# A change to a kernel

A Trainium2 kernel in raw Bass. Each change is traced through the code before it is run; then its result is given, and at the end why.

## The inputs

From the reference program:

~~~python
kernel_name = 'mk_perceiver_d4_seqx_r4_acc3f0'
~~~

The reference program's inputs, by name, type and shape:

~~~text
x: float32 [1, 128, 256]
ctx_768: float32 [1, 12544, 192]
L0_xattn_Wq: float32 [256, 256]
L0_xattn_bq: float32 [256]
L0_xattn_Wk: float32 [192, 256]
L0_xattn_bk: float32 [256]
L0_xattn_Wv: float32 [192, 256]
L0_xattn_bv: float32 [256]
L0_xattn_Wo: float32 [256, 256]
L0_xattn_bo: float32 [256]
L0_attn_Wq: float32 [256, 256]
L0_attn_Wk: float32 [256, 256]
L0_attn_Wv: float32 [256, 256]
L0_attn_Wproj: float32 [256, 256]
L0_attn_lq1: float32 [16]
L0_attn_lk1: float32 [16]
L0_attn_lq2: float32 [16]
L0_attn_lk2: float32 [16]
L0_ffn_w1: float32 [8, 256, 1024]
L0_ffn_b1: float32 [8, 1024]
L0_ffn_w2: float32 [8, 1024, 256]
L0_ffn_b2: float32 [8, 256]
L1_xattn_W_d2v: float32 [256, 192]
L1_xattn_b_d2v: float32 [256]
L1_xattn_W_img: float32 [256, 256]
L1_xattn_b_img: float32 [256]
L1_xattn_W_txt: float32 [256, 256]
L1_xattn_b_txt: float32 [256]
L1_xattn_W_att0: float32 [128, 256]
L1_xattn_b_att0: float32 [128]
L1_xattn_W_att1: float32 [128, 256]
L1_xattn_b_att1: float32 [128]
L1_xattn_W_f1: float32 [1024, 512]
L1_xattn_b_f1: float32 [1024]
L1_xattn_W_f2: float32 [256, 1024]
L1_xattn_b_f2: float32 [256]
L1_attn_W0: float32 [256, 256]
L1_attn_A_init: float32 [256, 8]
L1_attn_B_init: float32 [8, 256]
L1_attn_log_lr: float32 [256]
L1_attn_Wq: float32 [256, 256]
L1_attn_Wk: float32 [256, 256]
L1_attn_Wv: float32 [256, 256]
L1_attn_Wo: float32 [256, 256]
L1_attn_Wg: float32 [256, 256]
L1_attn_ln_g: float32 [256]
L1_attn_ln_b: float32 [256]
L1_attn_ls_g: float32 [256]
L1_ffn_gamma: float32 [256]
L1_ffn_beta: float32 [256]
L1_ffn_w_q: float32 [2048, 256]
L1_ffn_keys: float32 [8, 64, 2, 128]
L1_ffn_key_in: float32 [4096, 256]
L1_ffn_key_out: float32 [4096, 256]
L2_xattn_w_q: float32 [256, 1024]
L2_xattn_w_k: float32 [192, 1024]
L2_xattn_w_v: float32 [192, 1024]
L2_xattn_w_o: float32 [1024, 256]
L2_xattn_b_o: float32 [256]
L2_attn_W_q: float32 [256, 256]
L2_attn_b_q: float32 [256]
L2_attn_W_k: float32 [256, 256]
L2_attn_b_k: float32 [256]
L2_attn_W_v: float32 [256, 256]
L2_attn_b_v: float32 [256]
L2_attn_W_o: float32 [256, 256]
L2_attn_b_o: float32 [256]
L2_ffn_w_router: float32 [256]
L2_ffn_w_block: float32 [256, 256]
L3_xattn_Wq: float32 [256, 256]
L3_xattn_bq: float32 [256]
L3_xattn_Wkv: float32 [512, 192]
L3_xattn_bkv: float32 [512]
L3_xattn_Wo: float32 [256, 256]
L3_xattn_bo: float32 [256]
L3_attn_w_qkv: float32 [256, 3072]
L3_attn_w_out: float32 [1024, 256]
L3_attn_b_out: float32 [256]
L3_ffn_Wq: float32 [16, 256, 64]
L3_ffn_Wk: float32 [16, 256, 64]
L3_ffn_Wv: float32 [16, 8, 256, 64]
L3_ffn_Wo: float32 [16, 8, 64, 256]
L3_ffn_Wsel_v: float32 [16, 8, 256]
L3_ffn_Wsel_o: float32 [16, 8, 256]
L3_ffn_ln1_g: float32 [256]
L3_ffn_ln1_b: float32 [256]
L3_ffn_ln2_g: float32 [256]
L3_ffn_ln2_b: float32 [256]
L3_ffn_W1: float32 [256, 1024]
L3_ffn_b1: float32 [1024]
L3_ffn_W2: float32 [1024, 256]
L3_ffn_b2: float32 [256]
~~~

## The kernel

This version passes the check below. Parts that the changes do not touch are left out, as marked.

~~~python
import numpy as np
import concourse.bass as bass
from concourse import mybir
from contextlib import ExitStack
F32, BF16, F16 = mybir.dt.float32, mybir.dt.bfloat16, mybir.dt.float16
U32, I32 = mybir.dt.uint32, mybir.dt.int32
ALU = mybir.AluOpType
ACT = mybir.ActivationFunctionType
AX = mybir.AxisListType.X
T, C = 128, 256
NKV, CKV = 12544, 192
TILES = NKV // 128
CHUNK = 448
CHUNKS = NKV // CHUNK
RING = 4
PACK = 3 * 128 + CKV + 2
H = 16
# ... lines 18 to 20 left out
LAMBDA_INIT = 0.8 - 0.6 * float(np.exp(-0.3 * 4))
def columns(sizes):
    at, out = 0, {}
    for name, n in sizes:
        out[name] = (at, n)
# ... lines 26 to 32 stand in the diff
            ("b_d2v", 2), ("b_img", 2), ("b_txt", 256), ("b_att0", 1), ("b_att1", 1), ("r_att0", 128),
            ("r_att1", 128), ("b_f1", 1024), ("b_f2", 256)],
    "l1a": [("w0", 512), ("wq", 512), ("wk", 512), ("wv", 512), ("wo", 512), ("wg", 512), ("a", 16), ("b", 256),
            ("loglr", 256), ("lng", 256), ("lnb", 256), ("lsg", 256)],
    "l1f": [("wq", 4096), ("keys", 1024), ("gamma", 2), ("beta", 2)],
# ... lines 38 to 50 stand in the diff
WA_COLS = max(W_AT[k][1] for k in LAYERS[0::2])
WB_COLS = max(W_AT[k][1] for k in LAYERS[1::2])
TERN = 8704 - 4096
WA_COLS = max(WA_COLS, 8704)
assert W_AT["l1a"][1] <= TERN
BIG = NKV * 2
class Steps:
    def __init__(self, eng, name, sems, known, found):
        self.eng, self.name, self.sems, self.known, self.found = eng, name, sems, known, found
# ... lines 60 to 62 left out
    def sig(self, step=None):
        self.n += 1
        if step is not None:
            assert (self.layer, self.name, step) not in self.found, step
            self.found[(self.layer, self.name, step)] = self.n
        return self.sems[(self.layer, self.name)], 1
    def own(self):
        return self.sems[(self.layer, self.name)], self.n
    def at(self, engine, step, layer=None):
        layer = layer or self.layer
        if self.known is not None:
            assert (layer, engine, step) in self.known, (layer, engine, step)
        return self.sems[(layer, engine)], (self.known or {}).get((layer, engine, step), 1)
    def link(self, ins, step=None):
        ins.then_inc(*self.sig(step))
        self.eng.wait_ge(*self.own())
def bc(ap, axis, n):
    v = ap.unsqueeze(axis)
    shape = list(v.shape)
    shape[axis] = n
    return v.broadcast_to(shape)
def heads(ap, h):
    return ap.rearrange("p (h d) -> p h d", h=h)
def program(nc, d, upto, known, found):
    ctx = ExitStack()
    with ctx:
        def sb(name, shape, dt=F32):
            return ctx.enter_context(nc.sbuf_tensor(name, shape, dt))
        def sem(name):
            return ctx.enter_context(nc.semaphore(name))
        sp = act = dve = pe = pool = None
# ... lines 94 to 96 left out
        big = sb("big", [128, BIG])
        x = sb("x", [128, C])
        xn = sb("xn", [128, C])
        xnT = sb("xnT", [128, 2, 128])
        tmp = sb("tmp", [128, C])
        sm = sb("sm", [128, 96])
        ps = ctx.enter_context(nc.psum_tensor("ps", [128, 8, 512], F32))
        psf = ps[:, :, :].rearrange("p b n -> p (b n)")
        bigb = big[:, :].bitcast(BF16)
        def K(name, rows=128):
            a, n = C_AT[name]
            return consts[0:rows, a:a + n]
        ident = K("ident")
        def W(layer, name):
            a, n = W_AT[layer][0][name]
            return (wa if LAYERS.index(layer) % 2 == 0 else wb)[:, a:a + n]
        def Wk(layer, name, k):
            return W(layer, name).rearrange("p (k n) -> p k n", k=k)
        sems = {(l, e): sem(f"{l}_{e}_steps") for l in layers for e in ("pe", "act", "dve", "pool")}
        loaded = {l: sem(f"{l}_weights_loaded") for l in layers}
        consts_loaded, x_loaded, stored = sem("consts_loaded"), sem("x_loaded"), sem("out_stored")
        block = ctx.enter_context(nc.Block())
        def norm_dve(S, src, dst, groups, width, eps, tag, centre=True, col=0):
# ... lines 120 to 133 left out
        def norm_pool(S, groups, tag, col=0):
# ... lines 135 to 138 left out
        def enter_dve(S):
            norm_dve(S, x[:, :], xn[:, :], 1, C, 1e-5, "xn")
            S.eng.wait_ge(*S.at("pe", "xnT"))
            S.link(nc.vector.tensor_copy(xnT[:, :, :], ps[:, 0, 0:256].rearrange("p (c t) -> p c t", c=2)), "xnT")
        def transposes(dst, src, n, w=128):
# ... lines 144 to 146 left out
        def enter_pe(S):
            S.eng.wait_ge(*S.at("dve", "xn"))
            transposes(ps[:, 0, :], xn[:, :], 2).then_inc(*S.sig("xnT"))
            S.eng.wait_ge(*S.at("dve", "xnT"))
        def mm(out, pairs):
            for i, (a, b) in enumerate(pairs):
                last = nc.tensor.matmul(out, a, b, start=(i == 0), stop=(i == len(pairs) - 1))
            return last
        def leave_dve(S, out_ps, bias, also=None):
# ... lines 156 to 168 left out
        def softmax_act(S, s, tag):
            S.eng.wait_ge(*S.at("dve", tag + "_shifted"))
            nc.scalar.activation(s, s, ACT.Exp).then_inc(*S.sig(tag + "_exp"))
        XA = {"l0x": dict(dh=16, nm=2, scale=0.25, clip=True, n=0),
              "l2x": dict(dh=64, nm=8, scale=0.125, clip=False, n=1),
              "l3x": dict(dh=16, nm=2, scale=0.25, clip=False, n=2)}
        chunk_in = [sem(f"ctx_chunk_loaded{i}") for i in range(2)]
        tile_in = [sem(f"ctx_tile_loaded{i}") for i in range(RING)]
        group_in, group_hi, group_lo, group_stored = (sem("tile_group_loaded"), sem("tile_group_hi"),
                                                      sem("tile_group_lo"), sem("tile_group_stored"))
        split_ctx = nc.dram_tensor("split_ctx", (TILES, 2, 128, PACK), F16, kind="Internal").ap()
        cast_done, max_mm_done, max_red_done = sem("ctx_chunk_cast"), sem("max_scores_ready"), sem("max_scores_reduced")
        score_done, clip_done, probs_done, u_done = (sem("scores_ready"), sem("scores_clipped"),
                                                     sem("probs_ready"), sem("probs_used"))
        def area(at, *shape, dt=F32, rows=128):
            n = int(np.prod(shape))
            v = big[0:rows, at:at + n] if dt == F32 else big[:, :].bitcast(dt)[0:rows, 2 * at:2 * at + n]
            if len(shape) == 2:
                v = v.rearrange("p (a b) -> p a b", a=shape[0])
            return v
# ... lines 189 to 191 left out
        G4 = area(5120, 2048, dt=F16, rows=66)
        G2 = area(6144, 2048, rows=66)
# ... lines 194 to 199 left out
        parts = area(13312, RING, 2 * PACK, dt=F16).rearrange("p r (s n) -> p r s n", s=2)
# ... lines 201 to 203 left out
        hi7, lo7 = hl7[:, 0, :].rearrange("p (t n) -> p t n", t=GROUP), hl7[:, 1, :].rearrange("p (t n) -> p t n", t=GROUP)
        P = area(15626, 2, 1024)
        Ph, Pl = area(17674, 2, 1024, dt=F16), area(18698, 2, 1024, dt=F16)
        Mb = area(20096, 2048)
        diag = area(22144, 2048)
# ... lines 209 to 216 stand in the diff
        newmax = sb("newmax", [128, 16])
        cabs = sb("cabs", [128, 4])
        flag = sb("flag", [128, 4])
        def ctx_chunk(which, m):
            src = d["ctxT1"] if which == 0 else d["ctxT2"]
            return src[:, bass.ds(m * CHUNK, CHUNK)]
        def xattn_sp(l):
            n = XA[l]["n"]
            base = n * (CHUNKS // 2) * 32
# ... lines 226 to 252 left out
            if n == 0:
                sp.wait_ge(group_lo, TILES // GROUP)
                store(TILES // GROUP - 1)
                sp.wait_ge(group_stored, TILES // GROUP * 32)
            for half in range(2):
# ... lines 258 to 264 stand in the diff
                if half:
                    sp.wait_ge(u_done, b)
                else:
                    sp.wait_ge(max_mm_done, (n + 1) * CHUNKS * 4)
# ... lines 269 to 275 left out
        def xattn_act(S, l):
            cfg = XA[l]
# ... lines 278 to 282 left out
            def cast(m, u, first):
# ... lines 284 to 291 left out
                else:
                    nc.scalar.activation(c1b[:, u, :], c1[:, u, :], ACT.Copy)
                    nc.scalar.activation(c2b[:, u, :], c2[:, u, :], ACT.Copy).then_inc(cast_done, 1)
# ... lines 295 to 298 left out
            if n == 0:
                act.wait_ge(group_in, 16)
                nc.scalar.activation(hi7, pk7, ACT.Copy).then_inc(group_hi, 1)
            with act.Fori(1, CHUNKS // 2) as i:
                cast(i * 2, 0, False)
                cast(i * 2 + 1, 1, False)
                if n == 0:
# ... lines 306 to 311 stand in the diff
                    if not first:
                        act.wait_ge(u_done, t - 1 + b)
                    if cfg["clip"]:
                        act.wait_ge(clip_done, t + 1 + b)
                        src = P[:, u, :]
                    else:
                        act.wait_ge(score_done, t + 1 + b)
                        src = psf[:, u * 1024:u * 1024 + 1024]
                    nc.scalar.activation(Ph[:, u, :], src, ACT.Exp).then_inc(ph_done, 1)
                    nc.scalar.activation(P[:, u, :], src, ACT.Exp).then_inc(probs_done, 1)
# ... lines 322 to 326 left out
                S.eng.wait_ge(u_done, b + TILES)
                nc.scalar.activation(U1[:, half * 1024:half * 1024 + 1024], psf[:, 2048:3072], ACT.Copy)
                nc.scalar.activation(U2[:, half * 1024:half * 1024 + 1024], psf[0:65, 3072:4096], ACT.Copy
                                     ).then_inc(*S.sig(f"U{half}"))
        def xattn_pe(S, l):
            cfg = XA[l]
            n, nm, dh = cfg["n"], cfg["nm"], cfg["dh"]
            hpc = 128 // dh
            S.eng.wait_ge(loaded[l], 16)
            wq, wkT, wv, wo = Wk(l, "wq", 2), Wk(l, "wkT", nm), Wk(l, "wv", 2), Wk(l, "wo", nm)
# ... lines 337 to 342 stand in the diff
            for g in range(0, 2048, width):
                m = g // (hpc * 128)
                mm(psf[:, g:g + width], [(wkT[:, m, 0:128], Qbd[:, g:g + width])])
                last = mm(psf[:, 2048 + g:2048 + g + width], [(wkT[:, m, 128:256], Qbd[:, g:g + width])])
# ... lines 347 to 350 left out
            last.then_inc(*S.sig("G2"))
# ... lines 352 to 364 left out
            maxes(0, 0, True)
            maxes(1, 1, False)
            with pe.Fori(1, CHUNKS // 2) as i:
                maxes(i * 2, 0, False)
# ... lines 369 to 375 stand in the diff
            last.then_inc(*S.sig("maxrow"))
            S.eng.wait_ge(*S.at("dve", "maxrow"))
            def uses(r):
                return len(range(r, TILES, RING))
            def scores(t, u, r, turn):
                b = (2 * n + half) * TILES
                pe.wait_ge(tile_in[r], turn * 16 + 16 + (2 * n + half) * uses(r) * 16)
                hi, lo = parts[:, r, 0, :], parts[:, r, 1, :]
# ... lines 384 to 389 left out
                last.then_inc(score_done, 1)
            def gather(t, u, r, stop=False):
                b = (2 * n + half) * TILES
                hi, lo = parts[:, r, 0, :], parts[:, r, 1, :]
                def add(bank, rows, lhsT, rhs, stop=False):
                    return nc.tensor.matmul(ps[0:rows, bank, :], lhsT, rhs, start=False, stop=stop,
                                            skip_group_check=True)
                halves = [(g, slice(g * 512, g * 512 + 512)) for g in range(2)]
                pe.wait_ge(ph_done, t + 1 + b)
                for g, s in halves:
                    add(4 + g, 128, hi[:, 384:512], Ph[:, u, s])
                    add(4 + g, 128, lo[:, 384:512], Ph[:, u, s])
                    add(6 + g, 65, hi[:, 512:577], Ph[:, u, s])
                    add(6 + g, 65, lo[:, 512:577], Ph[:, u, s])
                pe.wait_ge(lo_done, t + 1 + b)
                for g, s in halves:
# ... lines 406 to 412 stand in the diff
                    pe.wait_ge(probs_done, b)
                for g in range(4):
                    nc.tensor.matmul(ps[:, 4 + g, :], zeros[:, 0:128], zeros[:, :], start=True, stop=False,
                                     skip_group_check=True)
                scores(0, 0, 0, 0)
                scores(1, 1, 1, 0)
                with pe.Fori(0, TILES // RING) as i:
                    for k in range(RING):
                        gather(i * RING + k, k % 2, k)
                        scores(i * RING + (k + 2), k % 2, (k + 2) % RING, i + (k + 2) // RING)
                gather(TILES - 2, 0, (TILES - 2) % RING)
                gather(TILES - 1, 1, (TILES - 1) % RING, True)
# ... lines 425 to 431 stand in the diff
            if cfg["clip"]:
                S.eng.wait_ge(*S.at("dve", "CK"))
                for h in range(H):
                    a = 512 + h * wvh
# ... lines 436 to 443 left out
        def rest(eng, t, u, b):
            eng.wait_ge(probs_done, t + 1 + b)
            eng.tensor_tensor(Pl[:, u, :], P[:, u, :], Ph[:, u, :], ALU.subtract).then_inc(lo_done, 1)
        def xattn_dve(S, l):
            cfg = XA[l]
# ... lines 449 to 454 stand in the diff
                    S.link(nc.vector.tensor_scalar(qT[:, m * 128:m * 128 + 128], src, W(l, "bq")[:, m:m + 1], scale,
                                                   ALU.add, ALU.mult))
                else:
                    S.link(nc.vector.tensor_scalar(qT[:, m * 128:m * 128 + 128], src, scale, None, ALU.mult))
# ... lines 459 to 467 left out
            S.eng.wait_ge(*S.at("pe", "G2"))
# ... lines 469 to 499 left out
            if cfg["clip"]:
                S.link(nc.vector.tensor_scalar(runmax[:, :], runmax[:, :], -1.0e4, 1.0e4, ALU.max, ALU.min))
            if n == 0:
                dve.wait_ge(group_stored, TILES // GROUP * 32)
# ... lines 504 to 539 stand in the diff
                S.link(nc.vector.tensor_scalar(CK2, K("ones", 65), flag[0:65, 1:2], None, ALU.mult), "CK")
            S.eng.wait_ge(*S.at("pe", "o"))
            wvh = dh + 1
            per = 512 // wvh
            for h0 in range(0, H, per):
# ... lines 545 to 565 left out
        ph_done, lo_done = sem("probs_hi_ready"), sem("probs_lo_ready")
        run_done, clip1_done, abs_steps = sem("running_max_updated"), sem("scores_bounded"), sem("absmax_steps")
        zeros = sb("zeros", [128, 512])
# ... lines 569 to 584 left out
        def project_pe(S, src, n, w, name="out"):
# ... lines 586 to 661 left out
        expert_in = [sem(f"expert_loaded{i}") for i in range(2)]
        up_done, biased_done, gelu_done, down_done, y_done = (sem("expert_up"), sem("expert_biased"),
                                                              sem("expert_gelu"), sem("expert_down"), sem("expert_y"))
# ... lines 665 to 698 left out
        def l0f_dve(S):
            S.eng.wait_ge(loaded["l0f"], 16)
            def expert(e, u):
# ... lines 702 to 706 left out
                nc.vector.tensor_tensor(yT[:, :, bass.ds(e * TE, TE)], heads(ps[:, 2 + u, 0:2 * TE], 2),
                                        bc(W("l0f", "b2")[:, bass.ds(e * 2, 2)], 2, TE), ALU.add).then_inc(y_done, 1)
# ... lines 709 to 721 left out
        at = 0
# ... lines 723 to 754 left out
        bit_in = [sem(f"l1x_chunk_loaded{i}") for i in range(2)]
        bs = {(p, e): sem(f"l1x_{p}_{e}") for p in ("pv0", "pv1") for e in ("pe", "act", "dve")}
# ... lines 757 to 759 left out
        stage_sem = {x: sem("l1x_" + x) for x in ("ctx_rounded", "ctx_cast", "vis_product", "vis_out", "max_taken",
                                                   "vis_rounded", "features_cast", "img_product", "img_out",
                                                   "kv_product", "kv_out", "score_product", "score_out", "score_max")}
        max_found = sem("l1x_max_found")
        def stage(x, p, m):
            return stage_sem[x], m + (1 + STAGE_BASE.get((p, x), 0))
        def slots(engine, *order):
            most = max(lag for _, lag in order)
            def slot(s, odd):
                for fn, lag in order:
                    if not isinstance(s, int) or 0 <= s + lag < CHUNKS:
                        fn(s + lag, (odd + lag) % 2)
# ... lines 772 to 789 left out
        def quantise(S, dst, src, j, step=None):
# ... lines 791 to 795 left out
        def per_chunk(engine, fn, start=1, n=CHUNKS):
# ... lines 797 to 813 left out
        def l1x_act(S):
# ... lines 815 to 856 left out
            for a in range(2):
# ... lines 858 to 860 left out
                def kv_out(m, u):
                    act.wait_ge(*stage("kv_product", kp, m))
                    if later(m):
                        act.wait_ge(*stage("score_product", kp, m - 2))
                    nc.scalar.activation(kvT[:, u, :], ps[:, u, 0:CHUNK], ACT.Identity, bias=bias,
                                         scale=osc[:, 3 + a:4 + a]).then_inc(stage_sem["kv_out"], 1)
# ... lines 867 to 884 left out
        def l1x_pe(S):
# ... lines 886 to 918 left out
            for a in range(2):
# ... lines 920 to 925 left out
                def kv_product(m, u):
                    if later(m):
                        pe.wait_ge(*stage("kv_out", kp, m - 2))
                    mm(ps[:, u, 0:CHUNK], [(w[:, c, :], qs[:, c, bass.ds(m * CHUNK, CHUNK)]) for c in range(2)]
                       ).then_inc(stage_sem["kv_product"], 1)
# ... lines 931 to 937 left out
                nc.tensor.matmul(ps[:, 4, :], zeros[:, 0:128], zeros[:, :], start=True, stop=False,
                                 skip_group_check=True)
# ... lines 940 to 1177 left out
        rows = area(5520, 4, 256)
        dots = area(6544, 64)
        prod = area(6608, 1024)
        acc = area(7632, 256)
# ... lines 1182 to 1282 left out
        def l1f_pool(S):
# ... lines 1284 to 1286 left out
            for ph, table in enumerate(("l1f_key_in", "l1f_key_out")):
                b = ph * HK
                with pool.Fori(0, HK // 4) as i:
                    for u in range(4):
                        pool.wait_ge(gidx, i * 4 + (u + 1 + b))
                        pool.wait_ge(filled, 2)
                        nc.gpsimd.indirect_dma_start(
                            rows[:, u, :], None, d[table][:, :],
                            bass.IndirectOffsetOnAxis(ap=idxc[:, u:u + 1], axis=0)).then_inc(grow_[u], 16)
# ... lines 1296 to 1298 left out
        def l2a_pe(S):
            l = "l2a"
            wq, wk, wv, wo = (Wk(l, k, 2) for k in ("wq", "wk", "wv", "wo"))
# ... lines 1302 to 1306 left out
            mm(ps[:, 3, 0:256], [(xnT[:, c, :], wv[:, c, :]) for c in range(2)]).then_inc(*S.sig("qkv"))
# ... lines 1308 to 1327 left out
            S.link(nc.vector.tensor_tensor(Vt, ps[:, 3, 0:256], W(l, "bv"), ALU.add))
# ... lines 1329 to 1348 left out
        def l2f_pe(S):
            S.eng.wait_ge(loaded["l2f"], 16)
            mm(ps[:, 1, 0:256], [(xnT[:, c, :], Wk("l2f", "w", 2)[:, c, :]) for c in range(2)]).then_inc(*S.sig("w"))
            S.eng.wait_ge(*S.at("dve", "sd"))
            mm(ps[:, 2, 0:128], [(K("ones"), sd)]).then_inc(*S.sig("row"))
# ... lines 1354 to 1356 left out
        def l2f_dve(S):
# ... lines 1358 to 1361 left out
            S.eng.wait_ge(*S.at("pe", "row"))
# ... lines 1363 to 1366 left out
            S.link(nc.vector.tensor_tensor(cmp1, cmp1, K("gt"), ALU.mult))
# ... lines 1368 to 1411 left out
            S.link(nc.vector.tensor_tensor(heads(cx, 8), heads(psf[:, 1024:2048], 8), bc(K("bd64"), 1, 8), ALU.mult), "cx")
# ... lines 1413 to 1435 left out
        head_in = [sem(f"head_weights_loaded{i}") for i in range(2)]
        hv_done, hv_mul, hv_sum, ho_mul, ho_T, ho_copy, ho_done = (
            sem("head_values"), sem("head_values_gated"), sem("head_values_summed"), sem("head_out_gated"),
            sem("head_out_transposed"), sem("head_out_copied"), sem("head_out_added"))
# ... lines 1440 to 1466 left out
        def l3f_pe(S):
            l = "l3f"
            wq, wk, sel, w1, w2 = Wk(l, "wq", 2), Wk(l, "wk", 2), Wk(l, "sel", 2), Wk(l, "w1", 2), Wk(l, "w2", 8)
# ... lines 1470 to 1473 left out
            mm(ps[:, 1, 0:256], [(xnT[:, c, :], sel[:, c, :]) for c in range(2)]).then_inc(*S.sig("qk"))
# ... lines 1475 to 1500 left out
            nc.tensor.matmul(ps[:, 4, 0:256], zeros[:, 0:128], zeros[:, 0:256], start=True, stop=False,
                             skip_group_check=True)
            def out(h, u, stop=False):
# ... lines 1504 to 1507 left out
                for k in range(4):
                    last = nc.tensor.matmul(ps[:, 4, 0:256], gvT[:, u, k * 128:k * 128 + 128],
                                            wst[:, u, k * 256:k * 256 + 256], start=False, stop=stop and k == 3,
                                            skip_group_check=True)
# ... lines 1512 to 1526 left out
        def l3f_dve(S):
# ... lines 1528 to 1536 left out
            e4 = geq.rearrange("p (h e j) -> p h e j", h=32, e=8)
# ... lines 1538 to 1581 left out
            def out(h, u, first):
                if not first:
                    dve.wait_ge(ho_T, h - 1)
                nc.vector.tensor_tensor(heads(gv[:, u, :], 8), bc(o4[:, bass.ds(h * 64, 64)], 1, 8),
                                        bc(gs[:, bass.ds(128 + h * 8, 8)], 2, 64), ALU.mult).then_inc(ho_mul, 1)
# ... lines 1587 to 1612 left out
        def l3f_act(S):
            S.eng.wait_ge(*S.at("pe", "qk"))
            nc.scalar.activation(gs, ps[:, 1, 0:256], ACT.Exp, scale=-1.0).then_inc(*S.sig("sel"))
# ... lines 1616 to 1624 left out
        DVE = dict(l0x=lambda S: xattn_dve(S, "l0x"), l2x=lambda S: xattn_dve(S, "l2x"),
                   l3x=lambda S: xattn_dve(S, "l3x"), l0a=l0a_dve, l0f=l0f_dve, l1x=l1x_dve, l1a=l1a_dve,
                   l1f=l1f_dve, l2a=l2a_dve, l2f=l2f_dve, l3a=l3a_dve, l3f=l3f_dve)
        SCAL = dict(l0x=lambda S: xattn_act(S, "l0x"), l2x=lambda S: xattn_act(S, "l2x"),
                    l3x=lambda S: xattn_act(S, "l3x"), l0a=l0a_act, l0f=l0f_act, l1x=l1x_act, l1a=l1a_act,
                    l1f=l1f_act, l2a=l2a_act, l2f=l2f_act, l3a=l3a_act, l3f=l3f_act)
        POOL = dict(l0x=lambda S: xattn_pool(S, "l0x"), l2x=lambda S: xattn_pool(S, "l2x"), l3x=lambda S: xattn_pool(S, "l3x"), l0a=l0a_pool, l1x=l1x_pool, l1a=l1a_pool, l1f=l1f_pool, l3f=l3f_pool)
        def xattn_pool(S, l):
            if XA[l]["n"] == 0:
# ... lines 1634 to 1644 stand in the diff
            nc.gpsimd.partition_all_reduce(flag[:, 3:4], flag[:, 2:3], 128, bass.bass_isa.ReduceOp.max
                                           ).then_inc(*S.sig("nan"))
        filled = sem("constants_filled")
        SPS = Steps(None, "sp", sems, known, found)
        DVE_S = SPS
# ... lines 1650 to 1657 left out
        def _(eng):
# ... lines 1659 to 1683 left out
        def _(eng):
# ... lines 1685 to 1687 left out
            nc.vector.memset(zeros[:, :], 0.0).then_inc(filled, 1)
# ... lines 1689 to 1696 left out
        def _(eng):
# ... lines 1698 to 1707 left out
        def _(eng):
# ... lines 1709 to 1716 left out
        def _(eng):
# ... lines 1718 to 1725 left out
def chunks(w):
    w = np.asarray(w)
    k = -(-w.shape[0] // 128)
    p = np.zeros((k * 128, w.shape[1]), w.dtype)
    p[:w.shape[0]] = w
    return p.reshape(k, 128, -1).transpose(1, 0, 2).reshape(128, -1)
def column(b):
    return np.asarray(b).reshape(-1, 128).T
def row(b):
    b = np.asarray(b).reshape(1, -1)
    return np.broadcast_to(b, (128, b.shape[1]))
def constants():
# ... lines 1738 to 1743 left out
    selm = np.zeros((128, 66), np.float32)
    selm[:, 64:] = -1
    parts = dict(
        ident=np.eye(128), ones=np.ones((128, 128)), selm=selm, causal=(i[None, :] <= i[:, None]),
# ... lines 1748 to 1753 stand in the diff
        keep=(i == 65)[:, None], less=np.where(i == 65, -1.0, 1.0)[:, None],
        tri8=np.broadcast_to((e8[None, :] < e8[:, None]).reshape(1, 64), (128, 64)))
    return np.concatenate([np.asarray(parts[n], np.float32) for n, _ in CONST_PARTS], axis=1)
def value_weights(wv, bv, dh):
    wv, bv = np.asarray(wv), np.asarray(bv)
    o = np.zeros((CKV + 1, H, dh + 1), wv.dtype)
    o[:CKV, :, :dh] = wv.reshape(CKV, H, dh)
# ... lines 1761 to 1773 stand in the diff
                    lk=row(np.concatenate([g("L0_attn_lk1"), g("L0_attn_lk2")])))
    if layer == "l0f":
        return dict(b1=column(g("L0_ffn_b1")), b2=column(g("L0_ffn_b2")))
    if layer == "l1x":
# ... lines 1778 to 1782 left out
    if layer == "l1a":
        p = "L1_attn_"
        return dict(w0=chunks(g(p + "W0")), wq=chunks(g(p + "Wq").T), wk=chunks(g(p + "Wk").T),
                    wv=chunks(g(p + "Wv").T), wo=chunks(g(p + "Wo").T), wg=chunks(g(p + "Wg").T),
# ... lines 1787 to 1790 left out
        return dict(wq=chunks(g("L1_ffn_w_q").T), keys=keys.transpose(1, 0, 2).reshape(128, -1),
                    gamma=column(g("L1_ffn_gamma")), beta=column(g("L1_ffn_beta")))
    if layer == "l2x":
        p = "L2_xattn_"
        none = np.zeros((1024,), np.float32)
        return dict(wq=chunks(g(p + "w_q")), wkT=cross(g(p + "w_k").T, none),
                    wv=chunks(value_weights(g(p + "w_v"), none, 64)), wo=chunks(g(p + "w_o")), bo=row(g(p + "b_o")))
    if layer == "l2a":
        p = "L2_attn_"
        return dict(wq=chunks(g(p + "W_q")), wk=chunks(g(p + "W_k")), wv=chunks(g(p + "W_v")), wo=chunks(g(p + "W_o")),
                    bq=column(g(p + "b_q")), bk=column(g(p + "b_k")), bv=row(g(p + "b_v")), bo=row(g(p + "b_o")))
    if layer == "l2f":
        return dict(wr=row(g("L2_ffn_w_router")), w=chunks(g("L2_ffn_w_block")))
    if layer == "l3x":
        p = "L3_xattn_"
        wkv = g(p + "Wkv").reshape(16, 2, 16, CKV)
        bkv = g(p + "bkv").reshape(16, 2, 16)
# ... lines 1808 to 1814 stand in the diff
    flat = lambda w: w.transpose(1, 0, 2).reshape(256, -1)
    sel = np.concatenate([g(p + "Wsel_v").reshape(128, 256), g(p + "Wsel_o").reshape(128, 256)]).T
    return dict(wq=chunks(flat(g(p + "Wq"))), wk=chunks(flat(g(p + "Wk"))), sel=chunks(sel), w1=chunks(g(p + "W1")),
                w2=chunks(g(p + "W2")), b1=column(g(p + "b1")), b2=row(g(p + "b2")), g1=row(g(p + "ln1_g")),
                n1=row(g(p + "ln1_b")), g2=row(g(p + "ln2_g")), n2=row(g(p + "ln2_b")))
def arrays_of(a, upto):
# ... lines 1821 to 1824 left out
    rest = ctxT[128:192].reshape(64, TILES, 128).transpose(1, 0, 2)
# ... lines 1826 to 1834 left out
    for l in LAYERS[:upto]:
        parts = weights(a, l)
# ... lines 1837 to 1851 left out
    for _ in range(2):
# ... lines 1853 to 1858 left out
~~~

## The check

Each version is built for the chip and then run in the instruction-level simulator with its race detector on. The run must end, and the outputs must be finite and agree with the reference within bounds. A version can fail by a data race, a semaphore race, a deadlock, NaN or inf, wrong values, a read of memory that it has not written, or a refusal by the build. The simulator fills memory that was never written with NaN and refuses most reads of bytes that still belong to an earlier tile. The race detector takes semaphore waits and drains, with what follows from them, as order. Queue order serves between TensorE's matmuls and transposes, except in the row-tile case below; on another engine it does not order a compute instruction's write after an earlier compute instruction's read, whatever the distance. It also counts as data races, when nothing orders them, two engines on one PSUM bank and 32-partition quadrant, reads included; two matmuls from different row tiles of one tiling mode into one bank and quadrant; and two Pool instructions in which different Q7 cores both read or both write the same 16 partitions, the cores being counted from each operand's start partition. A wait on an engine's compute instruction covers its earlier compute instructions. Most reads of SBUF or PSUM bytes last written under another tensor's name are refused, padding included.

## Change 1, to the kernel above

~~~diff
--- before.py
+++ after.py
@@ -26,7 +26,8 @@
         at += n
     return out, at
 W_PARTS = {
-    "l0x": [("wq", 512), ("wkT", 2 * 322), ("wv", 2 * 16 * 17), ("wo", 512), ("bq", 2), ("bo", 256)],
+    "l0x": [("wq", 512), ("wkT", 2 * 322), ("wv", 2 * 16 * 17), ("wo", 512), ("bq", 2), ("bo", 256),
+            ("wkv", 3 * 768), ("wq2", 1024), ("bq2", 4)],
     "l0a": [("wq", 512), ("wk", 512), ("wv", 512), ("wo", 512), ("lq", 32), ("lk", 32)],
     "l0f": [("b1", 64), ("b2", 16)],
     "l1x": [("d2v", 512), ("img", 512), ("txt", 512), ("att0", 256), ("att1", 256), ("f1", 4096), ("f2", 2048),
@@ -38,13 +39,14 @@
     "l2x": [("wq", 2048), ("wkT", 8 * 322), ("wv", 2 * 16 * 65), ("wo", 2048), ("bo", 256)],
     "l2a": [("wq", 512), ("wk", 512), ("wv", 512), ("wo", 512), ("bq", 2), ("bk", 2), ("bv", 256), ("bo", 256)],
     "l2f": [("wr", 256), ("w", 512)],
-    "l3x": [("wq", 512), ("wkT", 2 * 322), ("wv", 2 * 16 * 17), ("wo", 512), ("bq", 2), ("bo", 256)],
+    "l3x": [("wq", 512), ("wkT", 2 * 322), ("wv", 2 * 16 * 17), ("wo", 512), ("bq", 2), ("bo", 256),
+            ("wkv", 3 * 768), ("wq2", 1024), ("bq2", 4)],
     "l3a": [("wqkv", 6144), ("wo", 2048), ("bo", 256)],
     "l3f": [("wq", 2048), ("wk", 2048), ("sel", 512), ("w1", 2048), ("w2", 2048), ("b1", 8), ("b2", 256),
             ("g1", 256), ("n1", 256), ("g2", 256), ("n2", 256)],
 }
 CONST_PARTS = [("ident", 128), ("ones", 128), ("selm", 66), ("causal", 128), ("neg30", 128), ("neg10", 128),
-               ("lt", 128), ("gt", 128), ("bd64", 128), ("hm16", 8), ("hm64", 2), ("cos8", 8), ("sin8", 8),
+               ("lt", 128), ("gt", 128), ("bd64", 128), ("hm16", 8), ("hm64", 2), ("hm32", 4), ("lorow", 1), ("pick", 64), ("cos8", 8), ("sin8", 8),
                ("cos16", 16), ("sin16", 16), ("pos", 1), ("iota8", 8), ("tri8", 64), ("keep", 1), ("less", 1)]
 W_AT = {k: columns(v) for k, v in W_PARTS.items()}
 C_AT, C_COLS = columns(CONST_PARTS)
@@ -209,8 +211,37 @@
         att_o = area(22144, 1024)
         att_oT = area(23168, 1024)
         mean_o = area(24192, 256)
-        CK = area(16000, 128)
-        CK2 = area(16128, 128, rows=65)
+        CK = area(0, 128)
+        CK2 = area(128, 128, rows=65)
+        QA, QB = area(9216, 2048, dt=F16), area(10240, 2048, dt=F16)
+        Q32 = area(6144, 2048)
+        q32 = area(12800, 512)
+        w1h, w1l, w3_, w4_ = (area(11264 + 384 * i, 768, dt=F16) for i in range(4))
+        P4 = area(2048, RING, 1024)
+        KT4 = area(8192, RING, 256, dt=F16)
+        VV4 = area(8704, RING, 256, dt=F16)
+        khi = area(19722, 2, 256, dt=F16)
+        Lacc = area(22144, 2048)
+        U16 = area(15626, 2048)
+        kv_product_done, kv_cast_done, kv_ready = sem("tile_kv_product"), sem("tile_kv_cast"), sem("tile_kv_ready")
+        shifted_done, lsum_done = sem("scores_shifted"), sem("probs_summed")
+        def tile_slots(engine, *order):
+            most = max(lag for _, lag in order)
+            def slot(s, k):
+                for fn, lag in order:
+                    if not isinstance(s, int) or 0 <= s + lag < TILES:
+                        fn(s + lag, (k + lag) % RING)
+            for s in range(-most, RING):
+                slot(s, s % RING)
+            turns = (TILES - most) // RING
+            with engine.Fori(1, turns) as i:
+                for k in range(RING):
+                    slot(i * RING + k, k)
+            for s in range(turns * RING, TILES):
+                slot(s, s % RING)
+        def after(engine, semaphore, t, back, base):
+            if not isinstance(t, int) or t >= back:
+                engine.wait_ge(semaphore, t + (base + 1 - back))
         qT = att_oT
         sumc = sb("sumc", [128, 2 * CHUNKS])
         runmax = sb("runmax", [128, 16])
@@ -258,7 +289,10 @@
                 b = (2 * n + half) * TILES
                 def tile(t, u, first):
                     if not first:
-                        sp.wait_ge(u_done, t - RING + 1 + b)
+                        if XA[l]["dh"] == 16:
+                            sp.wait_ge(kv_product_done, t - RING + 1 + (n + half) * TILES)
+                        else:
+                            sp.wait_ge(u_done, t - RING + 1 + b)
                     sp.dma_start(parts[:, u, :, :],
                                  split_ctx[bass.ds(t, 1), :, :, :].rearrange("o s p n -> p (o s) n")
                                  ).then_inc(tile_in[u], 16)
@@ -306,6 +340,32 @@
                     act.wait_ge(group_in, i * 16 + 16)
                     act.wait_ge(group_stored, i * 32)
                     nc.scalar.activation(hi7, pk7, ACT.Copy).then_inc(group_hi, 1)
+            if cfg["dh"] == 16:
+                for half in range(2):
+                    b, b16 = (2 * n + half) * TILES, (n + half) * TILES
+                    def probs16(t, r):
+                        u = r % 2
+                        act.wait_ge(shifted_done, t + (1 + b16))
+                        after(act, u_done, t, 2, b)
+                        nc.scalar.activation(Ph[:, u, :], P4[:, r, :], ACT.Exp).then_inc(ph_done, 1)
+                        act.wait_ge(ph_done, t + (1 + b))
+                        nc.scalar.activation(P4[:, r, :], P4[:, r, :], ACT.Exp).then_inc(probs_done, 1)
+                    def kv_cast(t, r):
+                        u = r % 2
+                        act.wait_ge(kv_product_done, t + (1 + b16))
+                        after(act, kv_ready, t, 2, b16)
+                        after(act, u_done, t, RING, b)
+                        nc.scalar.activation(khi[:, u, :], ps[:, 6 + u, 0:256], ACT.Copy)
+                        nc.scalar.activation(heads(VV4[:, r, :], 2)[:, :, 0:64], heads(ps[:, 6 + u, 256:384], 2), ACT.Copy
+                                             ).then_inc(kv_cast_done, 1)
+                    if half:
+                        act.wait_ge(u_done, b)
+                        act.wait_ge(kv_ready, b16)
+                    tile_slots(act, (probs16, 1), (kv_cast, 4))
+                    S.eng.wait_ge(u_done, b + TILES)
+                    nc.scalar.activation(U16[:, half * 1024:half * 1024 + 1024], psf[:, 2048:3072], ACT.Copy
+                                         ).then_inc(*S.sig(f"U{half}"))
+                return
             for half in range(2):
                 b = (2 * n + half) * TILES
                 def probs(t, u, first):
@@ -337,6 +397,11 @@
             for m in range(nm):
                 last = mm(psf[:, 512 + m * 128:512 + m * 128 + 128],
                           [(wq[:, c, m * 128:m * 128 + 128], xnT[:, c, :]) for c in range(2)])
+            if dh == 16:
+                wq2 = Wk(l, "wq2", 2)
+                for m in range(4):
+                    last = mm(psf[:, 1024 + m * 128:1152 + m * 128],
+                              [(wq2[:, c, m * 128:m * 128 + 128], xnT[:, c, :]) for c in range(2)])
             last.then_inc(*S.sig("q"))
             S.eng.wait_ge(*S.at("dve", "Qbd"))
             width = min(hpc * 128, 512)
@@ -369,7 +434,7 @@
                 maxes(i * 2 + 1, 1, False)
             S.eng.wait_ge(*S.at("dve", "diag"))
             for g in range(4):
-                if cfg["clip"]:
+                if dh == 16:
                     last = mm(psf[:, g * 512:g * 512 + 512], [(K("ones"), diag[:, g * 512:g * 512 + 512])])
                 else:
                     last = mm(psf[0:66, g * 512:g * 512 + 512], [(K("selm"), diag[:, g * 512:g * 512 + 512])])
@@ -406,7 +471,47 @@
                     add(4 + g, 128, hi[:, 384:512], Pl[:, u, s], stop)
                     last = add(6 + g, 65, hi[:, 512:577], Pl[:, u, s], stop)
                 last.then_inc(u_done, 1)
-            for half in range(2):
+            for half in range(2) if dh == 16 else ():
+                b, b16 = (2 * n + half) * TILES, (n + half) * TILES
+                def kv_product(t, r):
+                    turn16 = (t - r) * (16 // RING) if not isinstance(t, int) else t // RING * 16
+                    pe.wait_ge(tile_in[r], turn16 + (16 + (2 * n + half) * uses(r) * 16))
+                    after(pe, kv_ready, t, 2, b16)
+                    hi, lo = parts[:, r, 0, :], parts[:, r, 1, :]
+                    for m in range(2):
+                        c = slice((2 * half + m) * 128, (2 * half + m) * 128 + 128)
+                        mm(ps[:, 6 + r % 2, m * 128:m * 128 + 128],
+                           [(w1h[:, c], hi[:, 0:128]), (w1l[:, c], hi[:, 0:128]), (w1h[:, c], lo[:, 0:128]),
+                            (w3_[:, c], hi[:, 128:256]), (w4_[0:66, c], lo[0:66, 256:384])])
+                    c = slice(512 + half * 128, 640 + half * 128)
+                    mm(ps[:, 6 + r % 2, 256:384],
+                       [(hi[:, 0:128], w1h[:, c]), (hi[:, 0:128], w1l[:, c]), (lo[:, 0:128], w1h[:, c]),
+                        (hi[:, 128:256], w3_[:, c]), (lo[0:66, 256:384], w4_[0:66, c])]).then_inc(kv_product_done, 1)
+                def scores16(t, r):
+                    pe.wait_ge(kv_ready, t + (1 + b16))
+                    after(pe, shifted_done, t, 2, b16)
+                    for m in range(2):
+                        kt = KT4[:, r, m * 128:m * 128 + 128]
+                        c = slice((2 * half + m) * 512, (2 * half + m) * 512 + 512)
+                        last = mm(ps[:, 2 * (r % 2) + m, :], [(kt, QA[:, c]), (kt, QB[:, c])])
+                    last.then_inc(score_done, 1)
+                def gather16(t, r):
+                    for rhs, ready in ((Ph, ph_done), (Pl, lo_done)):
+                        pe.wait_ge(ready, t + (1 + b))
+                        for m in range(2):
+                            last = nc.tensor.matmul(ps[:, 4 + m, :], VV4[:, r, m * 128:m * 128 + 128],
+                                                    rhs[:, r % 2, m * 512:m * 512 + 512], start=False, stop=False,
+                                                    skip_group_check=True)
+                    last.then_inc(u_done, 1)
+                if half:
+                    S.eng.wait_ge(*S.at("act", "U0"))
+                    pe.wait_ge(kv_ready, b16)
+                    pe.wait_ge(shifted_done, b16)
+                for g in range(2):
+                    nc.tensor.matmul(ps[:, 4 + g, :], zeros[:, 0:128], zeros[:, :], start=True, stop=False,
+                                     skip_group_check=True)
+                tile_slots(pe, (kv_product, 4), (gather16, 0), (scores16, 3))
+            for half in range(2) if dh != 16 else ():
                 b = (2 * n + half) * TILES
                 if half:
                     S.eng.wait_ge(*S.at("act", "U0"))
@@ -425,7 +530,13 @@
             S.eng.wait_ge(*S.at("act", "U1"))
             wvh = dh + 1
             per = 512 // wvh
-            for h in range(H):
+            if dh == 16:
+                pe.wait_ge(lsum_done, (n + 2) * TILES)
+                for h in range(H):
+                    c = slice(h * 128, h * 128 + 128)
+                    mm(psf[:, h * wvh:h * wvh + 16], [(U16[:, c], K("pick")[:, h % 4 * 16:h % 4 * 16 + 16])])
+                    last = mm(psf[:, h * wvh + 16:h * wvh + 17], [(Lacc[:, c], K("ones")[:, 0:1])])
+            for h in range(H) if dh != 16 else ():
                 a = (h // per) * 512 + (h % per) * wvh
                 last = mm(psf[:, a:a + wvh], [(U1[:, h * 128:h * 128 + 128], wv[:, 0, h * wvh:h * wvh + wvh]),
                                               (U2[:, h * 128:h * 128 + 128], wv[0:65, 1, h * wvh:h * wvh + wvh])])
@@ -449,6 +560,24 @@
             n, nm, dh, scale = cfg["n"], cfg["nm"], cfg["dh"], cfg["scale"]
             hpc = 128 // dh
             S.eng.wait_ge(*S.at("pe", "q"))
+            if dh == 16:
+                for m in range(4):
+                    S.link(nc.vector.tensor_scalar(q32[:, m * 128:m * 128 + 128], psf[:, 1024 + m * 128:1152 + m * 128],
+                                                   W(l, "bq2")[:, m:m + 1], scale, ALU.add, ALU.mult))
+                    S.link(nc.vector.tensor_tensor(heads(Q32[:, m * 512:m * 512 + 512], 4),
+                                                   bc(q32[:, m * 128:m * 128 + 128], 1, 4), bc(K("hm32"), 2, 128),
+                                                   ALU.mult))
+                S.link(nc.vector.tensor_copy(QA, Q32))
+                S.link(nc.vector.tensor_tensor(QB, Q32, QA, ALU.subtract))
+                wkv = Wk(l, "wkv", 3)
+                S.link(nc.vector.tensor_copy(w1h, wkv[:, 0, :]))
+                S.link(nc.vector.tensor_tensor(w1l, wkv[:, 0, :], w1h, ALU.subtract))
+                S.link(nc.vector.tensor_copy(w3_, wkv[:, 1, :]))
+                S.link(nc.vector.tensor_tensor(w3_[64:128, :], wkv[64:128, 1, :], w3_[64:128, :], ALU.subtract))
+                S.link(nc.vector.tensor_copy(w4_[0:66, :], wkv[0:66, 2, :]))
+                S.link(nc.vector.tensor_scalar(Q32[0:66, 0:768], wkv[0:66, 2, :], K("keep", 66), None, ALU.mult))
+                S.link(nc.vector.scalar_tensor_tensor(w4_[0:66, :], w4_[0:66, :], K("less", 66), Q32[0:66, 0:768],
+                                                      ALU.mult, ALU.add))
             for m in range(nm):
                 src = psf[:, 512 + m * 128:512 + m * 128 + 128]
                 if "bq" in W_AT[l][0]:
@@ -504,36 +633,44 @@
             S.link(nc.vector.tensor_tensor(heads(diag, H), bc(ident, 1, H), bc(runmax[:, :], 2, 128), ALU.mult),
                    "diag")
             S.eng.wait_ge(*S.at("pe", "maxrow"))
-            if cfg["clip"]:
+            if dh == 16:
                 S.link(nc.vector.tensor_copy(Mb, psf[:, 0:2048]))
+                S.link(nc.vector.memset(Lacc, 0.0), "maxrow")
+                for half in range(2):
+                    b, b16 = (2 * n + half) * TILES, (n + half) * TILES
+                    def kv_parts(t, r):
+                        u = r % 2
+                        dve.wait_ge(kv_cast_done, t + (1 + b16))
+                        nc.vector.scalar_tensor_tensor(KT4[:, r, :], khi[:, u, :], K("lorow"), ps[:, 6 + u, 0:256],
+                                                       ALU.mult, ALU.add)
+                        v = heads(VV4[:, r, :], 2)
+                        nc.vector.tensor_tensor(v[:, :, 64:128], heads(ps[:, 6 + u, 256:384], 2), v[:, :, 0:64],
+                                                ALU.subtract).then_inc(kv_ready, 1)
+                    def shift(t, r):
+                        dve.wait_ge(score_done, t + (1 + b))
+                        after(dve, lsum_done, t, RING, b16)
+                        src = psf[:, r % 2 * 1024:r % 2 * 1024 + 1024]
+                        if cfg["clip"]:
+                            nc.vector.tensor_scalar(P4[:, r, :], src, -1.0e4, 1.0e4, ALU.max, ALU.min
+                                                    ).then_inc(clip1_done, 1)
+                            dve.wait_ge(clip1_done, t + (1 + b))
+                            src = P4[:, r, :]
+                        nc.vector.tensor_tensor(P4[:, r, :], src, Mb[:, half * 1024:half * 1024 + 1024], ALU.subtract
+                                                ).then_inc(shifted_done, 1)
+                    if half:
+                        dve.wait_ge(lsum_done, b16)
+                        dve.wait_ge(u_done, b)
+                    tile_slots(dve, (kv_parts, 3), (shift, 2))
             else:
                 S.link(nc.vector.tensor_tensor(G2[64:66, :], G2[64:66, :], psf[64:66, 0:2048], ALU.add))
-            S.link(nc.vector.tensor_copy(G4, G2))
-            S.link(nc.vector.tensor_scalar(G2, G2, K("keep", 66), None, ALU.mult))
-            S.link(nc.vector.scalar_tensor_tensor(G4, G4, K("less", 66), G2, ALU.mult, ALU.add), "maxrow")
-            if not cfg["clip"]:
+                S.link(nc.vector.tensor_copy(G4, G2))
+                S.link(nc.vector.tensor_scalar(G2, G2, K("keep", 66), None, ALU.mult))
+                S.link(nc.vector.scalar_tensor_tensor(G4, G4, K("less", 66), G2, ALU.mult, ALU.add), "maxrow")
                 for half in range(2):
                     with dve.Fori(0, TILES // 2) as i:
                         rest(dve, i * 2, 0, (2 * n + half) * TILES)
                         rest(dve, i * 2 + 1, 1, (2 * n + half) * TILES)
-            else:
-                for half in range(2):
-                    b = (2 * n + half) * TILES
-                    def clip(t, u, first):
-                        dve.wait_ge(score_done, t + 1 + b)
-                        if not first:
-                            dve.wait_ge(lo_done, t - 1 + b)
-                        nc.vector.tensor_scalar(P[:, u, :], psf[:, u * 1024:u * 1024 + 1024], -1.0e4, 1.0e4,
-                                                ALU.max, ALU.min).then_inc(clip1_done, 1)
-                        dve.wait_ge(clip1_done, t + 1 + b)
-                        nc.vector.tensor_tensor(P[:, u, :], P[:, u, :], Mb[:, half * 1024:half * 1024 + 1024],
-                                                ALU.subtract).then_inc(clip_done, 1)
-                    clip(0, 0, True)
-                    clip(1, 1, True)
-                    with dve.Fori(1, TILES // 2) as i:
-                        clip(i * 2, 0, False)
-                        clip(i * 2 + 1, 1, False)
-                S.eng.wait_ge(u_done, 2 * TILES)
+            if cfg["clip"]:
                 S.link(nc.vector.tensor_reduce(flag[:, 0:1], sumc[:, 0:2 * CHUNKS:2], AX, ALU.add))
                 S.link(nc.vector.tensor_reduce(flag[0:65, 1:2], sumc[0:65, 1:2 * CHUNKS:2], AX, ALU.add))
                 S.link(nc.vector.tensor_scalar(CK, K("ones"), flag[:, 0:1], None, ALU.mult))
@@ -1634,11 +1771,20 @@
                 with pool.Fori(0, TILES // GROUP) as i:
                     pool.wait_ge(group_hi, i + 1)
                     nc.gpsimd.tensor_tensor(lo7, pk7, hi7, ALU.subtract).then_inc(group_lo, 1)
+            n = XA[l]["n"]
+            for half in range(2) if XA[l]["dh"] == 16 else ():
+                b, b16 = (2 * n + half) * TILES, (n + half) * TILES
+                def sums(t, r):
+                    pool.wait_ge(probs_done, t + (1 + b))
+                    nc.gpsimd.tensor_tensor(Pl[:, r % 2, :], P4[:, r, :], Ph[:, r % 2, :], ALU.subtract
+                                            ).then_inc(lo_done, 1)
+                    after(pool, lsum_done, t, 1, b16)
+                    acc = Lacc[:, half * 1024:half * 1024 + 1024]
+                    nc.gpsimd.tensor_tensor(acc, acc, P4[:, r, :], ALU.add).then_inc(lsum_done, 1)
+                if half:
+                    pool.wait_ge(u_done, b)
+                tile_slots(pool, (sums, 1))
             if XA[l]["clip"]:
-                for half in range(2):
-                    with pool.Fori(0, TILES // 2) as i:
-                        rest(pool, i * 2, 0, (2 * XA[l]["n"] + half) * TILES)
-                        rest(pool, i * 2 + 1, 1, (2 * XA[l]["n"] + half) * TILES)
                 nan_pool(S)
         def nan_pool(S):
             S.eng.wait_ge(*S.at("dve", "nan"))
@@ -1748,6 +1894,8 @@
         neg30=np.where(i[None, :] <= i[:, None], 0.0, -1e30), neg10=np.where(i[None, :] <= i[:, None], 0.0, -1e10),
         lt=(i[:, None] < i[None, :]), gt=(i[None, :] < i[:, None]), bd64=(i[:, None] // 64 == i[None, :] // 64),
         hm16=(i[:, None] // 16 == e8[None, :]), hm64=(i[:, None] // 64 == np.arange(2)[None, :]),
+        hm32=(i[:, None] // 32 == np.arange(4)[None, :]), lorow=np.where(i % 32 >= 16, -1.0, 0.0)[:, None],
+        pick=(i[:, None] % 64 == np.arange(64)[None, :]),
         cos8=np.cos(f8), sin8=np.sin(f8), cos16=np.cos(f16), sin16=np.sin(f16),
         pos=(1.0 / (1.0 + 0.1 * np.log(np.arange(1, T + 1, dtype=np.float32))))[:, None],
         iota8=np.broadcast_to(e8, (128, 8)),
@@ -1761,13 +1909,22 @@
     o[CKV, :, :dh] = bv.reshape(H, dh)
     o[CKV, :, dh] = 1
     return o.reshape(CKV + 1, -1)
+def twice(w):
+    return np.repeat(w.reshape(*w.shape[:-1], H, 1, 16), 2, axis=-2).reshape(*w.shape[:-1], 512)
+def key_value_weights(wk, bk, wv, bv):
+    w = np.concatenate([twice(wk), wv], axis=1)
+    b = np.concatenate([twice(bk), bv])[None]
+    last = np.concatenate([w[128:], b, b, np.zeros((62, 768), w.dtype)])
+    return np.concatenate([w[:128], np.concatenate([w[128:], w[128:]]), last], axis=1)
 def weights(a, layer):
     g = lambda n: np.asarray(a[n])
     cross = lambda wkT, bk: chunks(np.concatenate([wkT, wkT[:, 128:], wkT[:, 128:], bk[:, None], bk[:, None]], axis=1))
     if layer == "l0x":
         return dict(wq=chunks(g("L0_xattn_Wq")), wkT=cross(g("L0_xattn_Wk").T, g("L0_xattn_bk")),
                     wv=chunks(value_weights(g("L0_xattn_Wv"), g("L0_xattn_bv"), 16)), wo=chunks(g("L0_xattn_Wo")),
-                    bq=column(g("L0_xattn_bq")), bo=row(g("L0_xattn_bo")))
+                    bq=column(g("L0_xattn_bq")), bo=row(g("L0_xattn_bo")),
+                    wkv=key_value_weights(g("L0_xattn_Wk"), g("L0_xattn_bk"), g("L0_xattn_Wv"), g("L0_xattn_bv")),
+                    wq2=chunks(twice(g("L0_xattn_Wq"))), bq2=column(twice(g("L0_xattn_bq"))))
     if layer == "l0a":
         return dict(wq=chunks(g("L0_attn_Wq").T), wk=chunks(g("L0_attn_Wk").T), wv=chunks(g("L0_attn_Wv").T),
                     wo=chunks(g("L0_attn_Wproj").T), lq=row(np.concatenate([g("L0_attn_lq1"), g("L0_attn_lq2")])),
@@ -1808,7 +1965,9 @@
         wk, wv = wkv[:, 0].reshape(256, CKV), wkv[:, 1].reshape(256, CKV)
         return dict(wq=chunks(g(p + "Wq").T), wkT=cross(wk, bkv[:, 0].reshape(-1)),
                     wv=chunks(value_weights(wv.T, bkv[:, 1].reshape(-1), 16)), wo=chunks(g(p + "Wo").T),
-                    bq=column(g(p + "bq")), bo=row(g(p + "bo")))
+                    bq=column(g(p + "bq")), bo=row(g(p + "bo")),
+                    wkv=key_value_weights(wk.T, bkv[:, 0].reshape(-1), wv.T, bkv[:, 1].reshape(-1)),
+                    wq2=chunks(twice(g(p + "Wq").T)), bq2=column(twice(g(p + "bq"))))
     if layer == "l3a":
         return dict(wqkv=chunks(g("L3_attn_w_qkv")), wo=chunks(g("L3_attn_w_out")), bo=row(g("L3_attn_b_out")))
     p = "L3_ffn_"
~~~

### Trace

1. The diff in order.
   - `W_PARTS` l0x and l3x gain `wkv`, `wq2`, `bq2` (2304+1024+4 columns). `CONST_PARTS` gains `hm32`, `lorow`, `pick` (69 columns).
   - CK and CK2 move to 0 and 128. New areas: QA, QB, Q32, q32, four f16 weight tiles, P4, KT4, VV4, khi, Lacc, U16. Five semaphores, `tile_slots` and `after`.
   - SP: tile reuse waits on `kv_product_done` for dh 16.
   - ACT: `probs16`, `kv_cast`, U16.
   - PE: `wq2` product in bank 2; `maxrow` with ones; `kv_product` (banks 6, 7), `scores16` (0-3), `gather16` (4, 5); new `o`.
   - DVE: preparation, `kv_parts`, `shift`; the old clip loop and `wait_ge(u_done, 2 * TILES)` go.
   - Pool: `sums`. Host: `twice`, `key_value_weights`.

2. Widths. l0x becomes 2470+3332 = 5802 columns, under `WA_COLS` of at least 8704. l3x sits in wb with l1x, whose printed parts alone exceed that. `wkv` is three blocks of 768 = 2304. Its last block has 64+1+1+62 = 128 rows. `twice` makes 256 columns into 512, so `wq2` is 1024 and `bq2` is 4. Constants grow by 276 bytes a partition.

3. Areas, in fp32 columns. P4 2048-6144, Q32 6144-8192 (G2's place), KT4 8192-8704, VV4 8704-9216, QA 9216-10240, QB to 11264, weight tiles to 12800, q32 to 13312, where parts begins (ending 15624). U16 is 15626-17674 (old P, unused for dh 16). Ph and Pl end at 19722, khi at 19978, Mb starts at 20096. Lacc is diag's place. Do the unprinted areas (Qbd, chunk buffers, U1, U2) meet QA or the weight tiles during the maximum pass? Those lines are left out. 9216-13312 is 4096 columns, the size of U1 plus U2, which dh 16 no longer writes; nothing printed contradicts the placement.

4. Preparation. DVE waits on PE `q`, whose last matmul is now the fourth `wq2` product, and PE had waited on `loaded`. Bank 2 is read by DVE before the Qbd signal that lets PE write G there. Every step is an `S.link`, so QB reads a finished QA. Q32 is scratch until G2, which the same engine writes later. Row 65 of `w4_` becomes -f16(b)+b by `less` and `keep`; rows 64-127 of `w3_` become the low part. Both inputs of that subtraction start at partition 64.

5. Maxima. `K("ones")` times diag puts the maximum on all 128 partitions, and Mb copies it. `memset(Lacc)` overwrites diag after PE's `maxrow`, so the matmuls' reads are over. Its "maxrow" signal also releases PE's tile work.

6. `tile_slots` by hand. PE lag 4: s from -4 to 3, `turns` = 94//4 = 23, loop s 4-91, tail 92-97. kv_product covers 0..97: the loop's last is 95, the tail gives 96 and 97. Pool lag 1: turns 24, loop to 95, tail 96-97, so sums(97) comes at s = 96. `turn16` for t = 8, r = 0 is 8*4 = 32, the third load's wait being 48. The second half adds 25 or 24 uses times 16.

7. Does the pipeline cycle? At PE slot s, kv_product(s+4) needs kv_ready(s+2), DVE slot s-1, hence kv_cast(s+2), ACT slot s-2, hence gather(s-2), PE slot s-2. scores16(s+3) needs kv_parts(s+3), DVE slot s, hence kv_cast(s+3) at ACT slot s-1, after probs16(s) and gather(s-1). probs16(s) needs shift(s), whose scores came at PE slot s-3. Start: kv_product(0), cast, parts, scores16(0) at s = -3, shift(0) at DVE s = -2, probs16(0) at ACT s = -1. Every chain leads back to an earlier PE slot, so no wait is circular.

8. PSUM. kv_product(t) rewrites bank 6+t%2 after kv_ready(t-2); DVE had waited for ACT's cast, so both readers are covered and never read one bank together. scores16(t) waits shifted_done(t-2); the clip's read precedes that signal. Banks 4 and 5 restart in half 1 after ACT `U0`. Within a kv bank the three start/stop groups run one after another on disjoint columns, so a clear of bits harms no open sum, as the Trainium skill's PSUM page describes. `o` writes bank 0 after `lsum_done` (196, or 392 for n = 2), which follows the last shift.

9. SBUF slots. Ph[u] at t waits u_done(t-2); gather waited lo_done, so Pool's read of Ph is included. P4 is exponentiated in place after its own ph_done. shift(t) rewrites P4[r] after lsum_done(t-4), whose increment sits on Pool's later instruction. Pl[u] is rewritten after probs_done(t), itself after u_done(t-2). khi waits kv_ready(t-2). VV4[r] waits u_done(t-4). Is KT4[r] safe, since kv_parts waits only on the cast? The cast waited gather(t-4), which PE issued after scores16(t-4); that closes it. The Lacc chain waits lsum_done(t-1).

10. Second half. ints below `back` skip `after`, but ACT waits u_done and kv_ready, PE `U0`, kv_ready and shifted_done, DVE lsum_done and u_done, Pool u_done, all at the half's base. Bases: b16 is 0, 98 for l0x and 196, 294 for l3x, gapless because l2x does not count these; score_done and u_done keep 2n+half.

11. Arithmetic. K rows are four heads of 32, high 16 and low 16; `lorow` is -1 on the low ones, so ps-khi stands there. Q is repeated by `twice` and masked by `hm32`, so QA+QB meets hi+lo. V has 64 high and 64 low columns per group; `pick` adds i and i+64. Head 15 ends at 15*17+17 = 272, inside bank 0, as `per` = 30 expects. Lacc times ones gives the denominator.

12. The removed `u_done` wait guarded CK at 16000, inside P. CK is now at 0-256, which no dh 16 tile stage printed touches. DVE has also passed every shift. That removal leaves no reader exposed in the printed lines.

13. Operand rules. `scalar_tensor_tensor` and the V subtraction each take one PSUM tensor. Pool reads P4 and Ph in SBUF only. `gather16` never passes stop=True, unlike the old last gather; it carries skip_group_check, and the Trainium skill states `last_mm` has no observable effect on hardware.

14. Weighing. No race, cycle or index error follows from the printed lines. The riskiest access is KT4[r] overwritten by DVE, closed by `after(act, u_done, t, RING, b)` ahead of the cast. What stays open is the unprinted areas' overlap and the never-stopped group. The forecast is a pass.

Verdict before the run: it passes the check (chance of passing: 76 in 100).

### Result

The version passed the check.

## Why change 1 passed

A near version failed with a data race:

~~~text
RaceCondition: Single-core race (core 0)
WRITE(big) without proper synchronization with prior op READ(big) which is Pool instruction #216, but this WRITE is only synchronized with Pool instructions through #215.
Prior Instruction I-9209 :  PL TensorTensor wait:S[probs_summed]>=97 out=[dt.float32@big_set+22144:[[25088, 128], [1, 1024]]] in=[dt.float32@big_set+22144:[[25088, 128], [1, 1024]], dt.float32@big_set+3072:[[25088, 128], [1, 1024]]] op=AluOpType.add  update:S[probs_summed]++1
[cut]
~~~

From that version to this one:

~~~diff
--- before.py
+++ after.py
@@ -359,4 +359,7 @@
                         nc.scalar.activation(heads(VV4[:, r, :], 2)[:, :, 0:64], heads(ps[:, 6 + u, 256:384], 2), ACT.Copy
                                              ).then_inc(kv_cast_done, 1)
+                    if half:
+                        act.wait_ge(u_done, b)
+                        act.wait_ge(kv_ready, b16)
                     tile_slots(act, (probs16, 1), (kv_cast, 4))
                     S.eng.wait_ge(u_done, b + TILES)
@@ -503,4 +506,6 @@
                 if half:
                     S.eng.wait_ge(*S.at("act", "U0"))
+                    pe.wait_ge(kv_ready, b16)
+                    pe.wait_ge(shifted_done, b16)
                 for g in range(2):
                     nc.tensor.matmul(ps[:, 4 + g, :], zeros[:, 0:128], zeros[:, :], start=True, stop=False,
@@ -653,4 +658,7 @@
                         nc.vector.tensor_tensor(P4[:, r, :], src, Mb[:, half * 1024:half * 1024 + 1024], ALU.subtract
                                                 ).then_inc(shifted_done, 1)
+                    if half:
+                        dve.wait_ge(lsum_done, b16)
+                        dve.wait_ge(u_done, b)
                     tile_slots(dve, (kv_parts, 3), (shift, 2))
             else:
@@ -1774,4 +1782,6 @@
                     acc = Lacc[:, half * 1024:half * 1024 + 1024]
                     nc.gpsimd.tensor_tensor(acc, acc, P4[:, r, :], ALU.add).then_inc(lsum_done, 1)
+                if half:
+                    pool.wait_ge(u_done, b)
                 tile_slots(pool, (sums, 1))
             if XA[l]["clip"]:
~~~

The weakest place is the seam between the two halves. In `shift`, the guard on a `P4` slot is `after(dve, lsum_done, t, RING, b16)`, and `after` emits nothing for an integer t below 4. So for the first four shifts of half 1 the only wait on `lsum_done` is `dve.wait_ge(lsum_done, b16)`, which is 98 in `l0x`.

The near version lacks that line. Its message shows Pool's `sums(97)`: a wait of `probs_summed` >= 97, reading columns 3072-4095, which is `P4[:, 1, :]` since 2048 + 1024 = 3072. The writer is not named; it is likely the clip `tensor_scalar` of `shift(1)` in half 1.

Its order ran through `score_done`, PE's wait for `U0`, ACT's `u_done` of 98, and `gather16(97)`'s `lo_done`. That reaches Pool's subtraction, which fits #215, but not the following add, #216. Slot 0 was safe: its last reader, `sums(96)`, is earlier on Pool.

The deciding rule is the check's: a wait on a compute instruction covers that engine's earlier compute instructions, not its later ones. The Trainium skill likewise has the engines run in parallel, ordered only by semaphores. By the printed waits, the other six added waits repeat orders already carried by `U0` and `u_done`; removing them singly was not run.

On a chip. No chip run of this version is shown, and a pass in the simulator leaves that open.

The trace in hindsight. Step 10 decided it: it saw that small integers skip `after` and listed "DVE lsum_done and u_done" at the half's base. It did not tie that wait to `P4` slot 1, where the near version broke. Step 14 named `KT4` the riskiest access; the near version's run points to `P4` instead. The recounts hold: 5802 columns, 23 and 24 turns, 48, bases 0, 98, 196 and 294, and 272.

Step 3 rested on left-out lines for the unprinted areas and inferred their place from the sizes of `U1` and `U2`. The simulator pass settles that overlap, and the never-stopped group, for the check only.

To carry over. When a pipelined loop runs twice over the same slots and its reuse guard skips the first trips, find for each slot the last reader of the previous run, and check that the wait at the seam covers that instruction rather than an earlier one on its engine.
